# A change to a kernel

A Trainium2 kernel in Tile for eight cores. Each change is traced through the code before it is run; then its result is given, and at the end why.

## The reference

~~~python
import numpy as np
import jax
import jax.numpy as jnp
def _softmax(x, axis=-1):
    return jax.nn.softmax(x, axis=axis)
def _gelu(x):
    return jax.nn.gelu(x, approximate=True)
def _silu(x):
    return jax.nn.silu(x)
def _sigmoid(x):
    return jax.nn.sigmoid(x)
def _layernorm(x, axis=-1, eps=1e-05):
    m = jnp.mean(x, axis=axis, keepdims=True)
    v = jnp.var(x, axis=axis, keepdims=True)
    return (x - m) / jnp.sqrt(v + eps)
def _scatter_add(tgt, idx, src, axis=0):
    return tgt.at[idx].add(src)
def _segment_sum(src, seg, n):
    return jax.ops.segment_sum(src, seg, n)
kernel_name = 'mk_seq_postln_d1_jaxref_r8_86fc22'
def setup_float32(seed: int=0):
    np.random.seed(seed)
    _w = jnp.asarray
    def _L0_attn_setup():
        import jax, jax.numpy as jnp
        import numpy as np
        D_MODEL = 128
        NUM_HEADS = 16
        HEAD_DIM = D_MODEL // NUM_HEADS
        MAX_SEQ_LEN = 256
        def _rope_tables(seq_len, head_dim):
            inv_freq = 1.0 / 10000.0 ** (jnp.arange(0, head_dim, 2, dtype=jnp.float32) / head_dim)
            pos = jnp.arange(seq_len, dtype=jnp.float32)
            freqs = jnp.einsum('i,j->ij', pos, inv_freq)
            return (jnp.cos(freqs), jnp.sin(freqs))
        def _apply_rope(x, cos_half, sin_half):
            x_even = x[..., ::2]
            x_odd = x[..., 1::2]
            rot_even = x_even * cos_half - x_odd * sin_half
            rot_odd = x_even * sin_half + x_odd * cos_half
            return jnp.stack([rot_even, rot_odd], axis=-1).reshape(x.shape)
        key = jax.random.key(0)
        ks = jax.random.split(key, 9)
        B, S = (2, 256)
        glorot = lambda k: jax.random.normal(k, (D_MODEL, D_MODEL), dtype=jnp.float32) * (1.0 / np.sqrt(D_MODEL))
        return {'x': jax.random.normal(ks[0], (B, S, D_MODEL), dtype=jnp.float32), 'wq': glorot(ks[1]), 'bq': jnp.zeros((D_MODEL,), jnp.float32), 'wk': glorot(ks[2]), 'bk': jnp.zeros((D_MODEL,), jnp.float32), 'wv': glorot(ks[3]), 'bv': jnp.zeros((D_MODEL,), jnp.float32), 'wo': glorot(ks[4]), 'bo': jnp.zeros((D_MODEL,), jnp.float32)}
    _L0_attn_in = _L0_attn_setup()
    def _L0_ffn_setup():
        import jax, jax.numpy as jnp
        import numpy as np
        E = 8
        D = 128
        H = 256
        TOP_K = 2
        key = jax.random.key(0)
        k_x, k_g, k_w1, k_w2 = jax.random.split(key, 4)
        B, S = (4, 256)
        inp = {'input': jax.random.normal(k_x, (B, S, D), dtype=jnp.float32), 'Wg': jax.random.normal(k_g, (D, E), dtype=jnp.float32) * 0.02, 'W1': jax.random.normal(k_w1, (E, D, H), dtype=jnp.float32) * 0.02, 'b1': jnp.zeros((E, H), dtype=jnp.float32), 'W2': jax.random.normal(k_w2, (E, H, D), dtype=jnp.float32) * 0.02, 'b2': jnp.zeros((E, D), dtype=jnp.float32)}
        return inp
    _L0_ffn_in = _L0_ffn_setup()
    _d = {'L0_attn_x': _L0_attn_in['x'], 'L0_attn_wq': _L0_attn_in['wq'], 'L0_attn_bq': _L0_attn_in['bq'], 'L0_attn_wk': _L0_attn_in['wk'], 'L0_attn_bk': _L0_attn_in['bk'], 'L0_attn_wv': _L0_attn_in['wv'], 'L0_attn_bv': _L0_attn_in['bv'], 'L0_attn_wo': _L0_attn_in['wo'], 'L0_attn_bo': _L0_attn_in['bo'], 'L0_ffn_Wg': _L0_ffn_in['Wg'], 'L0_ffn_W1': _L0_ffn_in['W1'], 'L0_ffn_b1': _L0_ffn_in['b1'], 'L0_ffn_W2': _L0_ffn_in['W2'], 'L0_ffn_b2': _L0_ffn_in['b2']}
    _x0 = _d['L0_attn_x']
    _d['L0_attn_x'] = jax.random.normal(jax.random.fold_in(jax.random.key(0), 1), (16, 256, 128), dtype=_x0.dtype)
    del _x0
    return _d
def reference_float32(L0_attn_x, L0_attn_wq, L0_attn_bq, L0_attn_wk, L0_attn_bk, L0_attn_wv, L0_attn_bv, L0_attn_wo, L0_attn_bo, L0_ffn_Wg, L0_ffn_W1, L0_ffn_b1, L0_ffn_W2, L0_ffn_b2):
    def _L0_attn_ref(x, wq, bq, wk, bk, wv, bv, wo, bo):
        import jax, jax.numpy as jnp
        import numpy as np
        D_MODEL = 128
        NUM_HEADS = 16
        HEAD_DIM = D_MODEL // NUM_HEADS
        MAX_SEQ_LEN = 256
        def _rope_tables(seq_len, head_dim):
            inv_freq = 1.0 / 10000.0 ** (jnp.arange(0, head_dim, 2, dtype=jnp.float32) / head_dim)
            pos = jnp.arange(seq_len, dtype=jnp.float32)
            freqs = jnp.einsum('i,j->ij', pos, inv_freq)
            return (jnp.cos(freqs), jnp.sin(freqs))
        def _apply_rope(x, cos_half, sin_half):
            x_even = x[..., ::2]
            x_odd = x[..., 1::2]
            rot_even = x_even * cos_half - x_odd * sin_half
            rot_odd = x_even * sin_half + x_odd * cos_half
            return jnp.stack([rot_even, rot_odd], axis=-1).reshape(x.shape)
        B, S, _ = x.shape
        q = (x @ wq + bq).reshape(B, S, NUM_HEADS, HEAD_DIM)
        k = (x @ wk + bk).reshape(B, S, NUM_HEADS, HEAD_DIM)
        v = (x @ wv + bv).reshape(B, S, NUM_HEADS, HEAD_DIM)
        cos, sin = _rope_tables(S, HEAD_DIM)
        cos = cos[None, :, None, :]
        sin = sin[None, :, None, :]
        q = _apply_rope(q, cos, sin)
        k = _apply_rope(k, cos, sin)
        q = q.transpose(0, 2, 1, 3)
        k = k.transpose(0, 2, 1, 3)
        v = v.transpose(0, 2, 1, 3)
        scores = jnp.einsum('bhqd,bhkd->bhqk', q, k) / jnp.sqrt(jnp.float32(HEAD_DIM))
        causal = jnp.where(jnp.tril(jnp.ones((S, S), jnp.float32)) == 0, -1000000000.0, 0.0)
        scores = scores + causal
        attn = jax.nn.softmax(scores, axis=-1)
        out = jnp.einsum('bhqk,bhkd->bhqd', attn, v)
        out = out.transpose(0, 2, 1, 3).reshape(B, S, D_MODEL)
        return out @ wo + bo
    def _L0_ffn_ref(input, Wg, W1, b1, W2, b2):
        import jax, jax.numpy as jnp
        import numpy as np
        E = 8
        D = 128
        H = 256
        TOP_K = 2
        logits = jnp.einsum('bsd,de->bse', input, Wg)
        probs = jax.nn.softmax(logits, axis=-1)
        top_vals, top_idx = jax.lax.top_k(probs, TOP_K)
        top_vals = top_vals / jnp.sum(top_vals, axis=-1, keepdims=True)
        onehot = jax.nn.one_hot(top_idx, E, dtype=input.dtype)
        mask = jnp.sum(onehot, axis=2)
        scores = jnp.sum(onehot * top_vals[..., None], axis=2)
        xm = input[None] * jnp.moveaxis(mask, -1, 0)[..., None]
        h = jnp.einsum('ebsd,edh->ebsh', xm, W1) + b1[:, None, None, :]
        h = jax.nn.relu(h)
        y = jnp.einsum('ebsh,ehd->ebsd', h, W2) + b2[:, None, None, :]
        out = jnp.sum(y * jnp.moveaxis(scores, -1, 0)[..., None], axis=0)
        return out
    x = L0_attn_x
    x = _layernorm(x + _L0_attn_ref(x, L0_attn_wq, L0_attn_bq, L0_attn_wk, L0_attn_bk, L0_attn_wv, L0_attn_bv, L0_attn_wo, L0_attn_bo), axis=-1)
    x = _layernorm(x + _L0_ffn_ref(x, L0_ffn_Wg, L0_ffn_W1, L0_ffn_b1, L0_ffn_W2, L0_ffn_b2), axis=-1)
    return x
_drawn_inputs = setup_float32
def setup_float32(seed=0):
    import zlib
    import numpy as np
    out = dict(_drawn_inputs(seed))
    spreads = {'L0_attn_bq': (0.0, 0.413),
     'L0_attn_bk': (0.0, 0.52),
     'L0_attn_bv': (0.0, 0.1),
     'L0_attn_bo': (0.0, 0.1),
     'L0_ffn_b1': (0.0, 0.533),
     'L0_ffn_b2': (0.0, 0.1)}
    factors = {}
    for name, (base, spread) in spreads.items():
        noise = np.random.default_rng([zlib.crc32(name.encode()), seed]).standard_normal(out[name].shape)
        drawn = base * np.exp(spread * noise) if base else spread * noise
        out[name] = jnp.asarray(drawn.astype(out[name].dtype))
    for name, factor in factors.items():
        out[name] = (out[name] * factor).astype(out[name].dtype)
    return out
def setup_inputs():
    return {k: jnp.asarray(v).astype(jnp.bfloat16) for k, v in setup_float32(0).items()}
def reference(**inputs):
    out = reference_float32(**{k: v.astype(jnp.float32) for k, v in inputs.items()})
    return jax.tree.map(lambda v: v.astype(jnp.bfloat16), out)
~~~

## The kernel

This version passes the check below. Lines that stand in the diff are not repeated here, as marked.

~~~python
# ... lines 1 to 15 stand in the diff
    p = np.arange(128)
    ident = np.eye(128)
    f = (p % HD) // 2
    inv = 1.0 / 10000.0 ** (2.0 * f / HD)
    ang = inv[:, None] * np.arange(S)[None, :]
# ... lines 21 to 259 stand in the diff
~~~

## The check

Each version is built for the chip and then run in the instruction-level simulator with its race detector on. The run must end, and the outputs must be finite and agree with the reference within bounds. A version can fail by a data race, a semaphore race, a deadlock, NaN or inf, wrong values, a read of memory that it has not written, or a refusal by the build. The simulator fills memory that was never written with NaN and refuses most reads of bytes that still belong to an earlier tile. Tile gives a tile its slot at its first write; tiles of one tag take their slots in the order in which the code first writes them, while other ready work may be reordered; a deadlock over slots is found when the kernel is built.

## Change 1, to the kernel above

~~~diff
--- before.py
+++ after.py
@@ -1,15 +1,18 @@
 import math
+from contextlib import ExitStack
 import ml_dtypes
 import numpy as np
-import concourse.tile as tile
 from concourse import bass, mybir
 F32 = mybir.dt.float32
 BF16 = mybir.dt.bfloat16
+I32 = mybir.dt.int32
 ACT = mybir.ActivationFunctionType
 ALU = mybir.AluOpType
 AX = mybir.AxisListType
 PSUM = bass.MemoryType.PSUM
 D, H, HD, S, E, HID = 128, 16, 8, 256, 8, 256
+SCALE = 1.0 / math.sqrt(HD)
+LIMIT = 1e25
 def input_shard_spec():
     return {"L0_attn_x": (("core_a", "core_b", "hbm"), None, None)}
 def _constants():
@@ -21,239 +24,338 @@
     cos = np.cos(ang)
     sin = np.sin(ang) * np.where(p % 2 == 0, -1.0, 1.0)[:, None]
     hm = (((p % 32) // HD)[:, None] == np.arange(4)[None, :]).astype(np.float64)
-    e0 = np.zeros((128, 256))
-    e0[0] = 1.0
-    return np.concatenate([ident, cos, sin, hm, e0], axis=1).astype(ml_dtypes.bfloat16)
+    return np.concatenate([ident, cos, sin, hm], axis=1).astype(ml_dtypes.bfloat16)
 def kernel(tc, ins, outs):
     nc = tc.nc
     x, out = ins["L0_attn_x"], outs[0]
     consts = nc.inline_tensor(_constants(), name="attn_consts")
-    from contextlib import ExitStack
     with ExitStack() as es:
         cp = es.enter_context(tc.tile_pool(name="const", bufs=1))
         wp = es.enter_context(tc.tile_pool(name="work", bufs=2))
-        pp = es.enter_context(tc.tile_pool(name="probs", bufs=3))
+        pp = es.enter_context(tc.tile_pool(name="probs", bufs=4))
+        hp_ = es.enter_context(tc.tile_pool(name="hid", bufs=4))
         sc_ps = es.enter_context(tc.tile_pool(name="sc_ps", bufs=2, space=PSUM))
         av_ps = es.enter_context(tc.tile_pool(name="av_ps", bufs=1, space=PSUM))
         m_ps = es.enter_context(tc.tile_pool(name="m_ps", bufs=1, space=PSUM))
         h_ps = es.enter_context(tc.tile_pool(name="h_ps", bufs=2, space=PSUM))
-        x_sb = cp.tile([128, 4, D], BF16, name="x_sb")
-        nc.sync.dma_start(out=x_sb[:], in_=x.rearrange("b (t p) d -> p (b t) d", p=128))
-        cst = cp.tile([128, 128 + 512 + 4 + 256], BF16, name="cst")
-        nc.scalar.dma_start(out=cst[:], in_=consts[:])
+        nc.scalar.preload_act_table_set("natural_log_exp_and_others")
+        def row(ap):
+            return ap.rearrange("(o d) -> o d", o=1)
+        x_sb = cp.tile([128, 2, 2, D], BF16, name="x_sb")
+        nc.sync.dma_start(out=x_sb[:, 0], in_=x[0].rearrange("(p t) d -> p t d", t=2))
+        cst = cp.tile([128, 128 + 512 + 4], BF16, name="cst")
+        nc.scalar.dma_start(out=cst[:, 0:128], in_=consts[:, 0:128])
         wqk = cp.tile([128, 2, 2, D], BF16, name="wqk")
-        nc.sync.dma_start(out=wqk[:, 0, 0, :], in_=ins["L0_attn_wq"][:, :])
-        nc.scalar.dma_start(out=wqk[:, 1, 0, :], in_=ins["L0_attn_wk"][:, :])
+        nc.sync.dma_start(out=wqk[:, 1, 0, :], in_=ins["L0_attn_wk"][:, :])
+        nc.scalar.dma_start(out=wqk[:, 0, 0, :], in_=ins["L0_attn_wq"][:, :])
+        nc.sync.dma_start(out=cst[:, 128:], in_=consts[:, 128:])
+        nc.scalar.dma_start(out=x_sb[:, 1], in_=x[1].rearrange("(p t) d -> p t d", t=2))
         brow = cp.tile([128, 2, 2, D], BF16, name="brow")
-        nc.gpsimd.memset(brow[:], 0.0)
-        nc.gpsimd.dma_start(out=brow[0:1, 0, 0, :], in_=ins["L0_attn_bq"].rearrange("(o d) -> o d", o=1))
-        nc.gpsimd.dma_start(out=brow[0:1, 1, 0, :], in_=ins["L0_attn_bk"].rearrange("(o d) -> o d", o=1))
+        nc.vector.memset(brow[:], 0.0)
+        nc.gpsimd.dma_start(out=brow[0:1, 1, 0, :], in_=row(ins["L0_attn_bk"]))
+        nc.gpsimd.dma_start(out=brow[0:1, 0, 0, :], in_=row(ins["L0_attn_bq"]))
+        e0 = cp.tile([128, 256], BF16, name="e0")
+        nc.vector.memset(e0[:], 0.0)
+        nc.vector.memset(e0[0:1, :], 1.0)
+        rows = cp.tile([128, 2 * D + E * D], BF16, name="rows")
+        nc.vector.memset(rows[:], 0.0)
         wv = cp.tile([128, D], BF16, name="wv")
         nc.sync.dma_start(out=wv[:], in_=ins["L0_attn_wv"][:, :])
+        nc.gpsimd.dma_start(out=rows[0:1, 0:D], in_=row(ins["L0_attn_bv"]))
+        nc.gpsimd.dma_start(out=rows[0:1, D : 2 * D], in_=row(ins["L0_attn_bo"]))
+        nc.gpsimd.dma_start(
+            out=rows[0:1, 2 * D :], in_=ins["L0_ffn_b2"].rearrange("(o e) d -> o (e d)", o=1)
+        )
         wo = cp.tile([128, D], BF16, name="wo")
-        nc.scalar.dma_start(out=wo[:], in_=ins["L0_attn_wo"][:, :])
-        bv = cp.tile([128, 1], BF16, name="bv")
-        nc.sync.dma_start(out=bv[:], in_=ins["L0_attn_bv"].rearrange("(d o) -> d o", o=1))
-        rows = cp.tile([128, D + E * D], BF16, name="rows")
-        nc.gpsimd.memset(rows[:], 0.0)
-        nc.gpsimd.dma_start(out=rows[0:1, 0:D], in_=ins["L0_attn_bo"].rearrange("(o d) -> o d", o=1))
-        nc.gpsimd.dma_start(out=rows[0:1, D:], in_=ins["L0_ffn_b2"].rearrange("(o e) d -> o (e d)", o=1))
+        nc.sync.dma_start(out=wo[:], in_=ins["L0_attn_wo"][:, :])
         w1 = cp.tile([128, E, HID], BF16, name="w1")
-        nc.sync.dma_start(out=w1[:], in_=ins["L0_ffn_W1"].rearrange("e d h -> d e h"))
+        w1r = cp.tile([128, E, HID], BF16, name="w1r")
+        wg = cp.tile([128, E], BF16, name="wg")
+        wgr = cp.tile([128, E], BF16, name="wgr")
+        nc.vector.memset(wg[:], 0.0)
+        W1, Wg = ins["L0_ffn_W1"], ins["L0_ffn_Wg"]
+        nc.sync.dma_start(out=w1[0:127], in_=W1[:, 1:128, :].rearrange("e d h -> d e h"))
+        nc.sync.dma_start(out=w1[127:128], in_=ins["L0_ffn_b1"].rearrange("(o e) h -> o e h", o=1))
+        nc.sync.dma_start(
+            out=w1r[0:127], in_=W1[:, 0:1, :].rearrange("e d h -> d e h").to_broadcast([127, E, HID])
+        )
+        nc.sync.dma_start(out=wg[0:127], in_=Wg[1:128, :])
+        nc.sync.dma_start(out=wgr[0:127], in_=Wg[0:1, :].to_broadcast([127, E]))
         w2 = cp.tile([128, E, 2, D], BF16, name="w2")
-        nc.scalar.dma_start(out=w2[:], in_=ins["L0_ffn_W2"].rearrange("e (p c) d -> p e c d", c=2))
-        b1 = cp.tile([128, E, 2], BF16, name="b1")
-        nc.sync.dma_start(out=b1[:], in_=ins["L0_ffn_b1"].rearrange("e (p c) -> p e c", c=2))
-        wg = cp.tile([128, E], BF16, name="wg")
-        nc.sync.dma_start(out=wg[:], in_=ins["L0_ffn_Wg"][:, :])
+        nc.sync.dma_start(out=w2[:], in_=ins["L0_ffn_W2"].rearrange("e (p c) d -> p e c d", c=2))
         eps = cp.tile([128, 1], F32, name="eps")
         nc.vector.memset(eps[:], 1e-5)
+        ones = cp.tile([128, 1], BF16, name="ones")
+        nc.vector.memset(ones[:], 1.0)
         ident = cst[:, 0:128]
         rope = cst[:, 128:640].rearrange("p (t s) -> p t s", t=2)
         hmask = cst[:, 640:644]
-        e0 = cst[:, 644:900]
         hm32 = cp.tile([128, 4], F32, name="hm32")
         nc.vector.tensor_copy(hm32[:], hmask)
-        b1f = cp.tile([128, E, 2], F32, name="b1f")
-        nc.gpsimd.tensor_copy(b1f[:], b1[:])
-        bvf = cp.tile([128, 1], F32, name="bvf")
-        nc.gpsimd.tensor_copy(bvf[:], bv[:])
+        v_aug = cp.tile([128, 4, H, HD + 1], BF16, name="v_aug")
+        nc.gpsimd.memset(v_aug[:], 1.0)
         for src in (wqk, brow):
             v = src[:].rearrange("p n t (m two) -> p n t m two", two=2)
             for a in range(2):
-                eng = nc.vector if src is wqk else nc.gpsimd
-                eng.tensor_copy(v[:, :, 1, :, a], v[:, :, 0, :, 1 - a])
-        xT = cp.tile([128, 4, 128], BF16, name="xT")
-        xt_ps = m_ps.tile([128, 4, 128], BF16, name="xt_ps", tag="m")
-        for t in range(4):
-            nc.tensor.transpose(xt_ps[:, t, :], x_sb[:, t, :], ident)
-        nc.vector.tensor_copy(xT[:], xt_ps[:])
-        v_aug = cp.tile([128, 4, H, HD + 1], BF16, name="v_aug")
-        nc.gpsimd.memset(v_aug[:], 1.0)
+                nc.vector.tensor_copy(v[:, :, 1, :, a], v[:, :, 0, :, 1 - a])
+        x1 = [cp.tile([128, 2, D + 1], BF16, name=f"x1_{b}") for b in range(2)]
+        x1T = [cp.tile([128, 2, 128], BF16, name=f"x1T{b}") for b in range(2)]
+        gate = [cp.tile([128, 2, E], F32, name=f"gate{b}") for b in range(2)]
+        for b in range(2):
+            nc.vector.memset(x1[b][:, :, D : D + 1], 1.0)
+        yout = [cp.tile([128, 2, D], BF16, name=f"yout{b}") for b in range(2)]
+        stat = cp.tile([128, 4], F32, name="stat")
+        xT = [cp.tile([128, S], BF16, name=f"xT{b}") for b in range(2)]
         qrot, kmask = [None, None], [None, None]
         def project(b):
-            xb = xT[:, 2 * b : 2 * b + 2, :].rearrange("p t s -> p (t s)")
-            rot = []
-            for n in range(2):
+            xt_ps = m_ps.tile([128, 2, 128], BF16, name=f"xt_ps{b}", tag="m")
+            for t in range(2):
+                nc.tensor.transpose(xt_ps[:, t, :], x_sb[:, b, t, :], ident)
+            xv = xT[b][:].rearrange("d (p t) -> d t p", t=2)
+            nc.scalar.copy(xv, xt_ps[:])
+            rot = [None, None]
+            for n in (1, 0):
                 ps = h_ps.tile([128, 2, S], F32, name=f"qk_ps{b}{n}", tag="h")
                 for w in range(2):
-                    nc.tensor.matmul(ps[:, w, :], lhsT=wqk[:, n, w, :], rhs=xb, start=(w == 0), stop=False)
-                    nc.tensor.matmul(ps[:, w, :], lhsT=brow[:, n, w, :], rhs=e0, start=False, stop=(w == 1))
+                    nc.tensor.matmul(ps[:, w, :], lhsT=wqk[:, n, w, :], rhs=xT[b][:], start=(w == 0), stop=False)
+                for w in range(2):
+                    nc.tensor.matmul(ps[:, w, :], lhsT=brow[:, n, w, :], rhs=e0[:], start=False, stop=(w == 1))
                 t2 = wp.tile([128, 2, S], BF16, name=f"t2_{b}{n}", tag="t2")
                 nc.vector.tensor_tensor(t2[:], ps[:], rope, op=ALU.mult)
                 r = cp.tile([128, S], BF16, name=f"rot{b}{n}")
                 nc.vector.tensor_tensor(r[:], t2[:, 0, :], t2[:, 1, :], op=ALU.add)
-                rot.append(r)
-            qrot[b] = rot[0]
-            km = cp.tile([128, 4, S], BF16, name=f"kmask{b}")
-            for j in range(4):
-                nc.vector.tensor_scalar(km[:, j, :], rot[1][:], hm32[:, j : j + 1], None, op0=ALU.mult)
-            kmask[b] = km
+                rot[n] = r
+                if n == 1:
+                    km = cp.tile([128, 4, S], BF16, name=f"kmask{b}")
+                    for j in range(4):
+                        eng = nc.vector if b == 1 or j < 2 else nc.gpsimd
+                        eng.tensor_scalar(km[:, j, :], r[:], hm32[:, j : j + 1], None, op0=ALU.mult)
+            qrot[b], kmask[b] = rot[0], km
             vps = m_ps.tile([128, 2, D], F32, name=f"v_ps{b}", tag="m")
             for t in range(2):
-                nc.tensor.matmul(vps[:, t, :], lhsT=xT[:, 2 * b + t, :], rhs=wv[:], start=True, stop=True)
-            for t in range(2):
-                nc.scalar.copy(
-                    v_aug[:, 2 * b + t, :, 0:HD], vps[:, t, :].rearrange("p (h d) -> p h d", d=HD)
+                nc.tensor.matmul(
+                    vps[:, t, :], lhsT=xT[b][:, 128 * t : 128 * t + 128], rhs=wv[:], start=(t == 0), stop=False
                 )
-        def attention(b):
-            av = av_ps.tile([128, 2, H, HD + 1], F32, name=f"av{b}", tag="av")
+                nc.tensor.matmul(vps[:, t, :], lhsT=e0[:, 0:128], rhs=rows[:, 0:D], start=False, stop=(t == 1))
+            nc.scalar.copy(
+                v_aug[:, 2 * b : 2 * b + 2, :, 0:HD], vps[:].rearrange("p t (h d) -> p t h d", d=HD)
+            )
+        def attention(b, nm="", negmax=None):
+            av = av_ps.tile([128, 2, H, HD + 1], F32, name=f"av{nm}{b}", tag="av")
             for j in range(4):
                 for half in range(2):
-                    sc = sc_ps.tile([128, 2, 512], F32, name=f"sc{b}{j}{half}", tag="sc")
+                    sc = sc_ps.tile([128, 2, 512], F32, name=f"sc{nm}{b}{j}{half}", tag="sc")
                     for u in range(2):
                         i = 2 * half + u
                         rs = slice(32 * i, 32 * i + 32)
+                        h = 4 * i + j
                         for kt in range(2):
-                            nc.tensor.matmul(
-                                sc[:, u, 256 * kt : 256 * kt + 256 - 128 * kt],
+                            dst = sc[:, u, 256 * kt : 256 * kt + 256 - 128 * kt]
+                            nc.tensor.matmul(
+                                dst,
                                 lhsT=kmask[b][rs, j, 128 * kt : 128 * kt + 128],
                                 rhs=qrot[b][rs, 128 * kt : 256],
                                 start=True,
-                                stop=True,
-                            )
-                    pr = pp.tile([128, 2, 384], BF16, name=f"pr{b}{j}{half}", tag="pr")
-                    nc.scalar.activation(pr[:], sc[:, :, 0:384], ACT.Exp, scale=1.0 / math.sqrt(HD))
+                                stop=negmax is None,
+                            )
+                            if negmax is not None:
+                                nc.tensor.matmul(
+                                    dst,
+                                    lhsT=ident[0:16, h : h + 1].to_broadcast([16, 128]),
+                                    rhs=negmax[:, 128 * kt : 256],
+                                    start=False,
+                                    stop=True,
+                                )
+                    pr = pp.tile([128, 2, 384], BF16, name=f"pr{nm}{b}{j}{half}", tag="pr")
+                    nc.scalar.activation(pr[:], sc[:, :, 0:384], ACT.Exp, scale=SCALE)
                     diag = pr[:].rearrange("p u (k q) -> p u k q", q=128)[:, :, 0:3:2, :]
                     nc.gpsimd.affine_select(
                         diag, diag, [[0, 2], [0, 2], [1, 128]], ALU.is_ge, 0.0, base=0, channel_multiplier=-1
                     )
                     for u in range(2):
                         h = 4 * (2 * half + u) + j
-                        nc.tensor.matmul(av[:, 0, h, :], lhsT=pr[:, u, 0:128], rhs=v_aug[:, 2 * b, h, :], start=True, stop=True)
-                        nc.tensor.matmul(av[:, 1, h, :], lhsT=pr[:, u, 128:256], rhs=v_aug[:, 2 * b, h, :], start=True, stop=False)
-                        nc.tensor.matmul(av[:, 1, h, :], lhsT=pr[:, u, 256:384], rhs=v_aug[:, 2 * b + 1, h, :], start=False, stop=True)
+                        for t in range(2):
+                            nc.tensor.matmul(
+                                av[0:64, t, h, :], lhsT=pr[:, u, t:128:2], rhs=v_aug[:, 2 * b, h, :],
+                                start=True, stop=True,
+                            )
+                            nc.tensor.matmul(
+                                av[64:128, t, h, :], lhsT=pr[:, u, 128 + t : 256 : 2], rhs=v_aug[:, 2 * b, h, :],
+                                start=True, stop=False,
+                            )
+                            nc.tensor.matmul(
+                                av[64:128, t, h, :], lhsT=pr[:, u, 256 + t : 384 : 2], rhs=v_aug[:, 2 * b + 1, h, :],
+                                start=False, stop=True,
+                            )
             return av
-        def layernorm(src_of, dst, b, nm):
-            st = wp.tile([128, 2, 6], F32, name=f"st{nm}{b}", tag="st")
-            mv = wp.tile([128, 2, 2], F32, name=f"mv{nm}{b}", tag="mv")
+        def layernorm(src_of, dst_of, nm):
+            st = wp.tile([128, 2, 6], F32, name=f"st{nm}", tag="st")
+            mv = wp.tile([128, 2, 2], F32, name=f"mv{nm}", tag="mv")
             for t in range(2):
                 nc.vector.bn_stats(st[:, t, :], src_of(t))
+            for t in range(2):
                 nc.vector.bn_aggr(mv[:, t, :], st[:, t, :])
-            rs = wp.tile([128, 2], F32, name=f"rs{nm}{b}", tag="rs")
+            rs = wp.tile([128, 2], F32, name=f"rs{nm}", tag="rs")
             nc.scalar.activation(rs[:], mv[:, :, 1], ACT.Ln, bias=eps[:])
             nc.scalar.activation(rs[:], rs[:], ACT.Exp, scale=-0.5)
             for t in range(2):
                 nc.vector.tensor_scalar(
-                    dst[:, t, :], src_of(t), mv[:, t, 0:1], rs[:, t : t + 1], op0=ALU.subtract, op1=ALU.mult
+                    dst_of(t), src_of(t), mv[:, t, 0:1], rs[:, t : t + 1], op0=ALU.subtract, op1=ALU.mult
                 )
-        yout = cp.tile([128, 4, D], BF16, name="yout")
-        def post(b, av):
-            rec = wp.tile([128, 2, H], F32, name=f"rec{b}", tag="rec")
+        def finish_attention(b, av, nm=""):
+            rec = wp.tile([128, 2, H], F32, name=f"rec{nm}{b}", tag="rec")
             nc.vector.reciprocal(rec[:], av[:, :, :, HD])
-            att = wp.tile([128, 2, H, HD], BF16, name=f"att{b}", tag="att")
-            for t in range(2):
-                nc.vector.tensor_tensor(
-                    att[:, t], av[:, t, :, 0:HD], rec[:, t, :].unsqueeze(2).to_broadcast([128, H, HD]), op=ALU.mult
-                )
-            at_ps = m_ps.tile([128, 2, 128], BF16, name=f"at_ps{b}", tag="m")
+            att = wp.tile([128, 2, H, HD], BF16, name=f"att{nm}{b}", tag="att")
+            nc.vector.tensor_tensor(
+                att[:], av[:, :, :, 0:HD], rec[:].unsqueeze(3).to_broadcast([128, 2, H, HD]), op=ALU.mult
+            )
+            if not nm:
+                nc.vector.reduce_max(stat[:, 2 * b : 2 * b + 1], av[:, :, :, HD], axis=AX.XY)
+                nc.vector.reduce_max(stat[:, 2 * b + 1 : 2 * b + 2], rec[:], axis=AX.XY)
+            at_ps = m_ps.tile([128, 2, 128], BF16, name=f"at_ps{nm}{b}", tag="m")
             for t in range(2):
                 nc.tensor.transpose(at_ps[:, t, :], att[:, t].rearrange("p h d -> p (h d)"), ident)
-            aT = wp.tile([128, 2, 128], BF16, name=f"aT{b}", tag="aT")
-            nc.vector.tensor_scalar(aT[:], at_ps[:], bvf[:], None, op0=ALU.add)
-            z_ps = m_ps.tile([128, 2, D], F32, name=f"z_ps{b}", tag="m")
-            for t in range(2):
-                nc.tensor.matmul(z_ps[:, t, :], lhsT=aT[:, t, :], rhs=wo[:], start=(t == 0), stop=False)
-                nc.tensor.matmul(z_ps[:, t, :], lhsT=ident, rhs=x_sb[:, 2 * b + t, :], start=False, stop=False)
-                nc.tensor.matmul(z_ps[:, t, :], lhsT=e0[:, 0:128], rhs=rows[:, 0:D], start=False, stop=(t == 1))
-            x1 = wp.tile([128, 2, D], BF16, name=f"x1{b}", tag="x1")
-            layernorm(lambda t: z_ps[:, t, :], x1, b, "a")
-            x1_ps = m_ps.tile([128, 2, 128], BF16, name=f"x1_ps{b}", tag="m")
-            for t in range(2):
-                nc.tensor.transpose(x1_ps[:, t, :], x1[:, t, :], ident)
-            x1T = wp.tile([128, 2, 128], BF16, name=f"x1T{b}", tag="x1T")
-            nc.vector.tensor_copy(x1T[:], x1_ps[:])
-            lg_ps = m_ps.tile([128, 2, E], F32, name=f"lg_ps{b}", tag="m")
-            for t in range(2):
-                nc.tensor.matmul(lg_ps[:, t, :], lhsT=x1T[:, t, :], rhs=wg[:], start=(t == 0), stop=(t == 1))
-            lg = wp.tile([128, 2, E], F32, name=f"lg{b}", tag="lg")
-            nc.vector.tensor_copy(lg[:], lg_ps[:])
-            m8 = wp.tile([128, 2, 8], F32, name=f"m8{b}", tag="m8")
-            for t in range(2):
-                nc.vector.max(m8[:, t, :], lg[:, t, :])
-            d8 = wp.tile([128, 2, E], F32, name=f"d8{b}", tag="d8")
-            nc.vector.tensor_tensor(d8[:], lg[:], m8[:, :, 0:1].to_broadcast([128, 2, E]), op=ALU.subtract)
-            mk = wp.tile([128, 2, E], F32, name=f"mk{b}", tag="mk")
-            nc.vector.tensor_tensor(mk[:], lg[:], m8[:, :, 1:2].to_broadcast([128, 2, E]), op=ALU.is_ge)
+            aT = wp.tile([128, 2, 128], BF16, name=f"aT{nm}{b}", tag="aT")
+            nc.vector.tensor_copy(aT[:], at_ps[:])
+            z_ps = m_ps.tile([128, 2, D], F32, name=f"z_ps{nm}{b}", tag="m")
+            for t in range(2):
+                nc.tensor.matmul(z_ps[:, t, :], lhsT=ident, rhs=x_sb[:, b, t, :], start=(t == 0), stop=False)
+                nc.tensor.matmul(z_ps[:, t, :], lhsT=e0[:, 0:128], rhs=rows[:, D : 2 * D], start=False, stop=False)
+            for t in range(2):
+                nc.tensor.matmul(z_ps[:, t, :], lhsT=aT[:, t, :], rhs=wo[:], start=False, stop=(t == 1))
+            layernorm(lambda t: z_ps[:, t, :], lambda t: x1[b][:, t, 0:D], f"a{nm}{b}")
+            x1_ps = m_ps.tile([128, 2, 128], BF16, name=f"x1_ps{nm}{b}", tag="m")
+            for t in range(2):
+                nc.tensor.transpose(x1_ps[:, t, :], x1[b][:, t, 1 : D + 1], ident)
+            nc.vector.tensor_copy(x1T[b][:], x1_ps[:])
+            lg_ps = m_ps.tile([128, 2, E], F32, name=f"lg_ps{nm}{b}", tag="m")
+            for t in range(2):
+                nc.tensor.matmul(lg_ps[:, t, :], lhsT=x1T[b][:, t, :], rhs=wg[:], start=(t == 0), stop=(t == 1))
+            m8 = wp.tile([128, 2, 8], F32, name=f"m8{nm}{b}", tag="m8")
+            for t in range(2):
+                nc.vector.max(m8[:, t, :], lg_ps[:, t, :])
+            d8 = wp.tile([128, 2, E], F32, name=f"d8{nm}{b}", tag="d8")
+            nc.vector.tensor_tensor(d8[:], lg_ps[:], m8[:, :, 0:1].to_broadcast([128, 2, E]), op=ALU.subtract)
+            mk = wp.tile([128, 2, E], F32, name=f"mk{nm}{b}", tag="mk")
+            nc.vector.tensor_tensor(mk[:], lg_ps[:], m8[:, :, 1:2].to_broadcast([128, 2, E]), op=ALU.is_ge)
             nc.scalar.activation(d8[:], d8[:], ACT.Exp)
-            s = wp.tile([128, 2, E], F32, name=f"s{b}", tag="s")
+            s = gate[b]
             nc.vector.tensor_tensor(s[:], d8[:], mk[:], op=ALU.mult)
-            ss = wp.tile([128, 2], F32, name=f"ss{b}", tag="ss")
+            ss = wp.tile([128, 2], F32, name=f"ss{nm}{b}", tag="ss")
             nc.vector.reduce_sum(ss[:], s[:], axis=AX.X)
             nc.vector.reciprocal(ss[:], ss[:])
             nc.vector.tensor_tensor(s[:], s[:], ss[:].unsqueeze(2).to_broadcast([128, 2, E]), op=ALU.mult)
-            acc = wp.tile([128, 2, D], F32, name=f"acc{b}", tag="acc")
-            x1T2 = x1T[:].rearrange("p t s -> p (t s)")
-            yb = {}
+        def experts(b, big, nm=""):
+            n = 2 if big else 1
+            xt = x1T[b][:].rearrange("p t s -> p (t s)")
+            prod = wp.tile([128, 2, E, D], BF16, name=f"prod{nm}{b}", tag="prod")
             for g in range(2):
+                yp = []
                 for t in range(2):
-                    y = sc_ps.tile([128, 4, D], F32, name=f"y{b}{g}{t}", tag="sc")
+                    if big:
+                        y = h_ps.tile([128, 4, D], F32, name=f"y{nm}{b}{g}{t}", tag="h")
+                    else:
+                        y = h_ps.tile([128, 4, D], F32, name=f"y{nm}{b}{g}{t}", tag="h")
                     nc.tensor.matmul(
-                        y[:].rearrange("p e d -> p (e d)"),
-                        lhsT=e0[:, 0:128],
-                        rhs=rows[:, D + 512 * g : D + 512 * g + 512],
-                        start=True,
-                        stop=False,
+                        y[:].rearrange("p e d -> p (e d)"), lhsT=e0[:, 0:128],
+                        rhs=rows[:, 2 * D + 512 * g : 2 * D + 512 * g + 512], start=True, stop=False,
                     )
-                    yb[t] = y
-                for e4 in range(4):
-                    e = 4 * g + e4
-                    hp = h_ps.tile([128, 2, S], F32, name=f"h{b}{e}", tag="h")
-                    hs = wp.tile([128, 2, S], BF16, name=f"hs{b}{e}", tag="hs")
-                    for c in range(2):
-                        nc.tensor.matmul(hp[:, c, :], lhsT=w1[:, e, c::2], rhs=x1T2, start=(c == 0), stop=(c == 1))
-                    nc.scalar.activation(hs[:, 0, :], hp[:, 0, :], ACT.Relu, bias=b1f[:, e, 0:1])
-                    nc.vector.tensor_scalar(hs[:, 1, :], hp[:, 1, :], b1f[:, e, 1:2], 0.0, op0=ALU.add, op1=ALU.max)
-                    for t in range(2):
+                    yp.append(y)
+                for ee in range(0, 4, n):
+                    pool, tag = (sc_ps, "sc") if big else (m_ps, "m")
+                    hp = pool.tile([128, n, 2, S], F32, name=f"h{nm}{b}{g}{ee}", tag=tag)
+                    hs = hp_.tile([128, n, 2, S], BF16, name=f"hs{nm}{b}{g}{ee}", tag="hs")
+                    for k in range(n):
+                        e = 4 * g + ee + k
                         for c in range(2):
                             nc.tensor.matmul(
-                                yb[t][:, e4, :],
-                                lhsT=hs[:, c, 128 * t : 128 * t + 128],
-                                rhs=w2[:, e, c, :],
-                                start=False,
-                                stop=(e4 == 3 and c == 1),
-                            )
-                for e4 in range(4):
-                    e = 4 * g + e4
-                    for t in range(2):
-                        nc.vector.scalar_tensor_tensor(
-                            acc[:, t, :],
-                            yb[t][:, e4, :],
-                            s[:, t, e : e + 1],
-                            x1[:, t, :] if e == 0 else acc[:, t, :],
-                            op0=ALU.mult,
-                            op1=ALU.add,
+                                hp[:, k, c, :], lhsT=w1[:, e, c::2], rhs=xt, start=(c == 0), stop=(c == 1)
+                            )
+                    if big:
+                        nc.scalar.activation(hs[:], hp[:], ACT.Relu)
+                    else:
+                        nc.vector.tensor_scalar(hs[:], hp[:], 0.0, None, op0=ALU.max)
+                    for k in range(n):
+                        e = 4 * g + ee + k
+                        for t in range(2):
+                            for c in range(2):
+                                nc.tensor.matmul(
+                                    yp[t][:, ee + k, :], lhsT=hs[:, k, c, 128 * t : 128 * t + 128],
+                                    rhs=w2[:, e, c, :], start=False, stop=(ee + k == 3 and c == 1),
+                                )
+                for t in range(2):
+                    nc.vector.tensor_tensor(
+                        prod[:, t, 4 * g : 4 * g + 4, :], yp[t][:],
+                        gate[b][:, t, 4 * g : 4 * g + 4].unsqueeze(2).to_broadcast([128, 4, D]), op=ALU.mult,
+                    )
+            acc = m_ps.tile([128, 2, D], F32, name=f"acc{nm}{b}", tag="m")
+            for t in range(2):
+                nc.tensor.matmul(acc[:, t, :], lhsT=ident, rhs=x1[b][:, t, 0:D], start=(t == 0), stop=False)
+            for t in range(2):
+                for e in range(E):
+                    nc.tensor.matmul(
+                        acc[:, t, :], lhsT=ident, rhs=prod[:, t, e, :], start=False, stop=(t == 1 and e == E - 1)
+                    )
+            layernorm(lambda t: acc[:, t, :], lambda t: yout[b][:, t, :], f"b{nm}{b}")
+        def negated_row_max(b):
+            neg = wp.tile([128, 128], BF16, name=f"neg{b}", tag="neg")
+            nc.gpsimd.memset(neg[:], 0.0)
+            nc.gpsimd.affine_select(
+                neg[:], neg[:], [[-1, 128]], ALU.is_ge, -1e30, base=0, channel_multiplier=1
+            )
+            mx = wp.tile([128, 2, H], F32, name=f"mx{b}", tag="mx")
+            for i in range(4):
+                rs = slice(32 * i, 32 * i + 32)
+                for j in range(4):
+                    for qt in range(2):
+                        sc = m_ps.tile([128, 256], F32, name=f"mxs{b}{i}{j}{qt}", tag="m")
+                        n = 128 * (qt + 1)
+                        nc.tensor.matmul(
+                            sc[:, 0:n], lhsT=qrot[b][rs, 128 * qt : 128 * qt + 128], rhs=kmask[b][rs, j, 0:n],
+                            start=True, stop=False,
                         )
-            layernorm(lambda t: acc[:, t, :], yout[:, 2 * b : 2 * b + 2, :], b, "b")
+                        nc.tensor.matmul(sc[:, n - 128 : n], lhsT=ident, rhs=neg[:], start=False, stop=True)
+                        nc.vector.reduce_max(mx[:, qt, 4 * i + j : 4 * i + j + 1], sc[:, 0:n], axis=AX.X)
+            nm = wp.tile([128, 2, H], BF16, name=f"nm{b}", tag="nm")
+            nc.vector.tensor_scalar(nm[:], mx[:], -1.0, None, op0=ALU.mult)
+            nmT_ps = m_ps.tile([16, 2, 128], BF16, name=f"nmT_ps{b}", tag="m")
+            for qt in range(2):
+                nc.tensor.transpose(nmT_ps[:, qt, :], nm[:, qt, :], ident)
+            nmT = wp.tile([16, 256], BF16, name=f"nmT{b}", tag="nmT")
+            nc.vector.tensor_copy(nmT[:], nmT_ps[:].rearrange("h q s -> h (q s)"))
+            return nmT
         project(0)
         project(1)
+        nc.vector.tensor_tensor(wg[0:127], wg[0:127], wgr[0:127], op=ALU.subtract)
+        nc.vector.tensor_tensor(w1[0:127], w1[0:127], w1r[0:127], op=ALU.subtract)
         av0 = attention(0)
-        post(0, av0)
         av1 = attention(1)
-        post(1, av1)
-        every = cp.tile([128, 8, 4, D], BF16, name="every")
-        with tc.collective(replica_groups=[list(range(8))], shared_outs=[every[:]], sems=1) as cc:
-            (recv,) = cc.sems
-            inc = cc.remote_dma_broadcast_einops(every[:], yout[:], remote_sem=recv, repeat="R p t f -> S p R t f")
-            cc.wait_inc(recv, inc, acquire=[every[:]])
-        nc.sync.dma_start(out=out.rearrange("(r b) (t p) d -> p r (b t) d", r=8, p=128), in_=every[:].rearrange("p r t d -> p r t d"))
+        finish_attention(0, av0)
+        finish_attention(1, av1)
+        good = cp.tile([128, 4], BF16, name="good")
+        nc.vector.tensor_scalar(good[:], stat[:], LIMIT, None, op0=ALU.is_le)
+        n_ps = m_ps.tile([1, 4], F32, name="n_ps", tag="m")
+        nc.tensor.matmul(n_ps[:], lhsT=ones[:], rhs=good[:], start=True, stop=True)
+        cnt = cp.tile([1, 1], I32, name="cnt")
+        with nc.allow_low_precision("exact small integers"):
+            nc.vector.reduce_sum(cnt[:], n_ps[:], axis=AX.X)
+        flag = nc.values_load(cnt[0:1, 0:1], min_val=0, max_val=512)
+        experts(0, False)
+        with tc.If(flag < 512, preferred_fallthrough_block=False):
+            for b in range(2):
+                av = attention(b, "s", negated_row_max(b)[:])
+                finish_attention(b, av, "s")
+                if b == 0:
+                    experts(0, False, "s")
+        experts(1, True)
+        for b in range(2):
+            every = cp.tile([128, 8, 2, D], BF16, name=f"every{b}")
+            with tc.collective(replica_groups=[list(range(8))], shared_outs=[every[:]], sems=1) as cc:
+                (recv,) = cc.sems
+                inc = cc.remote_dma_broadcast_einops(
+                    every[:], yout[b][:], remote_sem=recv, repeat="R p t f -> S p R t f"
+                )
+                cc.wait_inc(recv, inc, acquire=[every[:]])
+            nc.sync.dma_start(
+                out=out.rearrange("(r b) (p t) d -> b p r t d", b=2, t=2)[b], in_=every[:]
+            )
~~~

### Trace

1. Hunks in order.
 - Header: drops `import concourse.tile`, adds `I32`, `SCALE`, `LIMIT`. `consts` shrinks to 128+256+256+4 = 644 columns, as in `cst`.
 - Pools: `probs` and `hid` get 4 buffers.
 - Loads: tokens become `(p t)`, `x_sb` is `[128, 2, 2, D]`; `e0` and `rows` are built by memset; `w1r`, `wgr`, `ones`, `stat` and per-batch `x1`, `x1T`, `gate`, `yout`, `xT` are new; `b1f`, `bvf` go.
 - `project`: per-batch transposes in tag `m`, key first, two `kmask` slices on GpSimd, value bias by matmul.
 - `attention`: outputs split at partition 64, optional `negmax`.
 - `finish_attention`, `experts`: column-1 trick, tags `h`, `m`, `sc`.
 - Tail: `flag`, `tc.If`, two collectives.

2. PSUM space. `sc` is [128,2,512] F32 = 4096 B, two banks, two slots: 4. `av` is 2·16·9·4 = 1152 B: 1. `m` at most 2048 B: 1. `h` 2048 B, two slots: 2. Total 8. The large expert tile `[128, 2, 2, S]` in tag `sc` is 4096 B, so it does not enlarge the tag. SBUF growth is a few tens of KiB at most, well under the capacity.

3. Token order. `x_sb[p, b, t]` is token 2p+t. `xv` views `xT` as `d (p t) -> d t p`, so column 2p+t receives it: `xT` is in sequence order, matching the RoPE columns. Does the attention output return to 2p+t? For p<64, `pr[:, u, t:128:2]` gives query 2p+t; for p≥64, `128 + t : 256 : 2` gives 128+2(p-64)+t = 2p+t. `256 + t : 384 : 2` is the second key tile for those same queries. Output `(p t)` and residual use the same order. The orders agree.

4. Accumulation bits. In `av`, does one head's start erase another's open sum? For t=0, h=0: `av[0:64]` starts and ends; `av[64:128]` starts, and the next matmul adds. By the Trainium skill's PSUM page, start clears bits in the bank for the written quadrants only; the finished neighbours keep their data. The sole open pair is adjacent in the code at the same addresses. For `ps` in `project`: w=0 starts and clears, w=1 without start overwrites, then both biases add. `vps`, `z_ps` and `acc` follow the same form: t=0 starts, t=1 finds clear bits. `y` starts with a full 512-column bias matmul. No sum is lost.

5. Row tiles. `sc[:, u]` occupies one bank per u, and each u uses a single 32-row strip, so the unconditional path puts no two row tiles into one bank. With `negmax`, a strip 32i and a K=16 matmul at row 0 write one bank, which the skill's PSUM page warns about. Only the guarded branch does so; step 9 decides whether it is entered.

6. Slot order of `av` with one buffer: `av0 = attention(0)` then `av1 = attention(1)`, before `finish_attention(0, av0)`. Is this a cycle? The first write of av1 waits for av0's last reader. The readers are `reciprocal`, the `att` multiply and `reduce_max` into `stat`, all on VectorE, and they need only av0, `rec`, `att`, `stat`. `attention(1)` has no VectorE instruction. Meanwhile it can fill two `sc` and four `pr` slots and stall. The readers are ready work that may be moved ahead, so av0 is released and av1 continues. No cycle forms.

7. Other tags. `m` order from `finish_attention(0, av0)` up to `tc.If`: at0, z0, x1_0, lg0, at1, z1, x1_1, lg1, `n_ps`, eight `hp`, acc. Each is read out before its successor needs the slot. In `experts(0, False)` both `h` slots hold y for g=0; `hp` cycles through `m`; `prod` frees y; g=1 repeats. For the big case `hp` uses `sc`, two experts per tile, four tiles, and `hs` has four slots. Nothing here waits on a later holder.

8. The column-1 trick. Does `x1[b][:, t, 1 : D + 1]` read written bytes? Columns 0..127 come from the layernorm and column 128 from the memset of 1.0. Row k<127 of `x1T` is feature k+1 and row 127 is ones. Since a normalised row sums to zero, x0 = -sum of the rest, so `W1[1:] - W1[0]` is exact up to rounding, and row 127 holds `b1`. `wg` row 127 remains 0 from its memset. The subtracts touch 0:127, where `w1r` and `wgr` are written; both come before `experts` and the logits. Rounding the differences to BF16 shifts logits by about 5e-4 and could swap near-tied experts for a few tokens, with an output change near 0.1 on unit scale. That is a small share of tokens, though the tolerance is not printed.

9. The guard. `good` is 1 where `stat` ≤ 1e25; four columns by 128 partitions sum to 512 through `ones`. Are all entries finite? q and k have spread near 1 with bias 0.5, so scaled scores are single digits to perhaps low tens; row sums and reciprocals lie far under 1e25, and the diagonal keeps each sum positive. So `cnt` = 512, exact in BF16 inputs and F32 sums, and `flag < 512` is false. The branch is skipped. 512 lies within `max_val`. `allow_low_precision` covers the I32 reduction.

10. Operand legality. Two-input VectorE operations take at most one PSUM input: `lg_ps` with `m8`, `av` with `rec`, `yp` with `gate`. GpSimd `tensor_scalar` and `affine_select` use SBUF only. PSUM engine writes are absent. `att` has three free dimensions. SBUF starts are BF16-aligned. Relu needs no switch: the skill's ScalarE page puts it in every table set, while the preloaded set holds exp and ln.

11. Collectives. `every0` and `every1` have separate names in `cp`, so no earlier tile owns those bytes. Each has its own `sems=1`, its own `wait_inc(recv, inc, acquire=...)`, and the out DMA reads after the acquire. `experts(0)` writes `yout[0]`, and both broadcasts read distinct tiles. The printed lines request one semaphore per context and do not show sharing. Out rearrangement gives [128, 8, 2, 128] for each b, matching `every`.

12. Weighing. No fault is certain. The riskiest new access is the av1 write into the single `av` slot, closed by the VectorE `reciprocal(rec[:], av[:, :, :, HD])` and its fellow readers needing nothing later. Residual doubt lies in builder handling of `tc.If`, the double collective and expert swaps. The forecast is a pass.

Verdict before the run: it passes the check (chance of passing: 75 in 100).

### Result

The version passed the check.

## Why change 1 passed

A near version gave wrong values:

~~~text
AssertionError: relative error 3.307797e-02 > 2e-2
assert 0.03307796788398231 < 0.02
~~~

From that version to this one:

~~~diff
--- before.py
+++ after.py
@@ -327,4 +327,6 @@
         project(0)
         project(1)
+        nc.vector.tensor_tensor(wg[0:127], wg[0:127], wgr[0:127], op=ALU.subtract)
+        nc.vector.tensor_tensor(w1[0:127], w1[0:127], w1r[0:127], op=ALU.subtract)
         av0 = attention(0)
         av1 = attention(1)
@@ -340,5 +342,5 @@
         flag = nc.values_load(cnt[0:1, 0:1], min_val=0, max_val=512)
         experts(0, False)
-        with tc.If(flag < 512):
+        with tc.If(flag < 512, preferred_fallthrough_block=False):
             for b in range(2):
                 av = attention(b, "s", negated_row_max(b)[:])
~~~

The easiest place to break is the shifted operand. `x1[b][:, t, 1 : D + 1]` hands the experts and the gate features 1 to 127 plus a column of ones, so feature 0 is never multiplied. The rule comes from the code: `layernorm` subtracts the mean, so a row sums to zero (up to rounding), and feature 0 equals minus the sum of the other 127. Its weight can therefore be folded in as W[k] − W[0], for k from 1 to 127.

The fold is done by the two `op=ALU.subtract` lines on `wg[0:127]` and `w1[0:127]`. They stand after the loads of `w1r` and `wgr` and before the first reader in `finish_attention` or `experts`. Row 127 is left alone: it holds `b1` in `w1` and the memset zero in `wg`.

The near version lacks both lines. It drops feature 0's term from every logit and every hidden unit, giving finite numbers with relative error 0.0331 against 0.02. The other differing line, `preferred_fallthrough_block=False`, is likely a matter of block layout; no run separates it from the subtracts. Which subtract carries more of the error is not run either.

On a chip. No chip run of this version is shown, and a pass in the simulator leaves that open.

The trace in hindsight. Step 8 decided it: it tied the column of ones, the zero row sum and the two subtracts together, and checked that they precede the logits and `experts`. The recounts hold: 644 constant columns, eight PSUM banks, 512 flags, eight `hp` tiles and four big ones.

Its open doubt about BF16 rounding and swapped experts is settled within the bound of 0.02; the amounts 5e-4 and 0.1 were estimates. Step 6's reordering of the `av0` readers is settled for the build. Step 9's claim that the branch is skipped rests on the input spreads. Step 5's two row tiles in one bank exist in the guarded branch alone.

To carry over. When a change drops an input feature by relying on a normalised row summing to zero, check that every weight reading that input has the dropped row subtracted before its first use, and that the row reused for the bias is left out of the subtraction.
